# A change to a kernel

A Trainium2 kernel in raw Bass. Each change is traced through the code before it is run; then its result is given, and at the end why.

## The inputs

From the reference program:

~~~python
kernel_name = 'mk_gnn_resnorm_d1_gnn_r8_f50dca'
_drawn_inputs = setup_inputs
def setup_inputs(seed: int=0):
    np.random.seed(seed)
    _w = jnp.asarray
    def _rec_inputs():
        import jax
        import jax.numpy as jnp
        _gk = jax.random.key(seed)
        x = -0.0001006 + 1 * jax.random.normal(jax.random.fold_in(_gk, 1), (6250, 96), jnp.float32)
        src = jax.random.randint(jax.random.fold_in(_gk, 2), (100000,), 0, 6250, jnp.int32)
        dst = jnp.minimum((6250 * jax.random.uniform(jax.random.fold_in(_gk, 3), (100000,)) ** 2.0).astype(jnp.int32), 49999)
        _o = jnp.argsort(dst, stable=True)
        src = src[_o]
        dst = dst[_o]
        edge_attr_96 = 5.93493e-05 + 1.00006 * jax.random.normal(jax.random.fold_in(_gk, 11), (100000, 96), jnp.float32)
        return (x, src, dst, edge_attr_96)
    x, src, dst, edge_attr_96 = _rec_inputs()
    def _L0_gnn_setup():
        import jax, jax.numpy as jnp
        import numpy as np
        N_NODES = 6250
        N_EDGES = 100000
        IN_DIM = 96
        NUM_HEADS = 8
        HEAD_DIM = IN_DIM // NUM_HEADS
        key = jax.random.key(seed)
        ks = jax.random.split(key, 11)
        s = 1.0 / np.sqrt(IN_DIM)
        return {'x': jax.random.normal(ks[0], (N_NODES, IN_DIM), dtype=jnp.float32), 'edge_index': jax.random.randint(ks[1], (2, N_EDGES), 0, N_NODES, dtype=jnp.int64), 'edge_attr': jax.random.normal(ks[2], (N_EDGES, IN_DIM), dtype=jnp.float32), 'Wq': jax.random.normal(ks[3], (IN_DIM, IN_DIM), dtype=jnp.float32) * s, 'bq': jax.random.normal(ks[4], (IN_DIM,), dtype=jnp.float32) * s, 'Wk': jax.random.normal(ks[5], (IN_DIM, IN_DIM), dtype=jnp.float32) * s, 'bk': jax.random.normal(ks[6], (IN_DIM,), dtype=jnp.float32) * s, 'We': jax.random.normal(ks[7], (IN_DIM, IN_DIM), dtype=jnp.float32) * s, 'be': jax.random.normal(ks[8], (IN_DIM,), dtype=jnp.float32) * s, 'Wv': jax.random.normal(ks[9], (IN_DIM, IN_DIM), dtype=jnp.float32) * s, 'bv': jax.random.normal(ks[10], (IN_DIM,), dtype=jnp.float32) * s}
    _L0_gnn_all = _L0_gnn_setup()
    _L0_gnn_in = {k: v for k, v in _L0_gnn_all.items() if k in ('Wq', 'bq', 'Wk', 'bk', 'We', 'be', 'Wv', 'bv')}
    del _L0_gnn_all
    return {'x': x, 'src': src, 'dst': dst, 'edge_attr_96': edge_attr_96, 'L0_gnn_Wq': _L0_gnn_in['Wq'], 'L0_gnn_bq': _L0_gnn_in['bq'], 'L0_gnn_Wk': _L0_gnn_in['Wk'], 'L0_gnn_bk': _L0_gnn_in['bk'], 'L0_gnn_We': _L0_gnn_in['We'], 'L0_gnn_be': _L0_gnn_in['be'], 'L0_gnn_Wv': _L0_gnn_in['Wv'], 'L0_gnn_bv': _L0_gnn_in['bv']}
def setup_inputs(seed=0):
    import zlib
    import numpy as np
    out = dict(_drawn_inputs(seed))
    spreads = {}
    factors = {}
    for name, (base, spread) in spreads.items():
        noise = np.random.default_rng([zlib.crc32(name.encode()), seed]).standard_normal(out[name].shape)
        drawn = base * np.exp(spread * noise) if base else spread * noise
        out[name] = jnp.asarray(drawn.astype(out[name].dtype))
    for name, factor in factors.items():
        out[name] = (out[name] * factor).astype(out[name].dtype)
    return out
~~~

## The kernel

This version passes the check below. Parts that the changes do not touch are left out, as marked.

~~~python
import math
from contextlib import ExitStack
import numpy as np
import concourse.bass as bass
from concourse import mybir
F32 = mybir.dt.float32
BF16 = mybir.dt.bfloat16
I32 = mybir.dt.int32
U32 = mybir.dt.uint32
ALU = mybir.AluOpType
ACT = mybir.ActivationFunctionType
AX_X = mybir.AxisListType.X
P = 128
N_NODES, N_EDGES = 6250, 100000
HEADS, HEAD_DIM = 8, 12
DIM = HEADS * HEAD_DIM
SUMS = DIM + HEADS
EPS_Z, EPS_NORM, CLIP = 1e-6, 1e-5, 5.0
GROUP_TILES = 4
GROUP = GROUP_TILES * P
GROUPS = -(-N_EDGES // GROUP)
# ... lines 22 to 38 stand in the diff
SPANS = -(-(N_NODES + 1) // SPAN)
ACC_NODES = SPANS * SPAN
FINAL_TILES = 4
# ... lines 42 to 49 stand in the diff
def tiles_of(group):
    return min(GROUP_TILES, TILES - group * GROUP_TILES)
# ... lines 52 to 59 left out
def stores_of(step):
    first, n = step * FINAL_TILES, tiles_in(step)
    whole = min(n, N_NODES // P - first)
    return [(0, whole, P)] * (whole > 0) + [(whole, 1, N_NODES % P)] * (whole < n)
# ... lines 64 to 84 stand in the diff
        iota = sb("iota", [P, SPAN], F32)
        part_i = sb("part_i", [P, 1], I32)
        neg_part = sb("neg_part", [P, 1], F32)
        ident = sb("ident", [P, P], F32)
        eps_norm = sb("eps_norm", [P, 1], F32)
        sqrt_eps = sb("sqrt_eps", [P, 1], F32)
        x_both = sb("x_both", [P, TABLE_ROWS], F32)
# ... lines 92 to 108 stand in the diff
        dst_f = sb("dst_f", [P, GROUPS * GROUP_TILES], F32)
        rel_f = sb("rel_f", [P, GROUPS * GROUP_TILES], F32)
# ... lines 111 to 123 left out
        streams = sb("streams", [1, 1], F32)
# ... lines 125 to 137 stand in the diff
        acc_t = sb("acc_t", [SUMS, ACC_NODES], F32)
        rows_f = acc_t[0:PAIRS, 0:2 * GROUP].rearrange("p (j e) -> p j e", j=2)
# ... lines 140 to 146 stand in the diff
        z_eps = sb("z_eps", [P, FINAL_RING, FINAL_TILES, HEADS], F32)
        total = sb("total", [P, FINAL_RING, FINAL_TILES], F32)
        neg_mean = sb("neg_mean", [P, FINAL_RING, FINAL_TILES], F32)
        var = sb("var", [P, FINAL_RING, FINAL_TILES], F32)
# ... lines 151 to 166 stand in the diff
        l_rows = sem("l_rows")
# ... lines 168 to 170 left out
        c_ones = sem("c_ones")
        c_iota = sem("c_iota")
        c_id0 = sem("c_id0")
        c_ident = sem("c_ident")
# ... lines 175 to 187 stand in the diff
        x_kv = sem("x_kv")
# ... lines 189 to 194 left out
        e_kv = [sem(f"e_kv{i}") for i in range(KV_RING)]
        e_ea = [sem(f"e_ea{i}") for i in range(EA_RING)]
        e_rel = [sem(f"e_rel{i}") for i in range(REL_RING)]
# ... lines 198 to 204 stand in the diff
        e_kqe = sem("e_kqe")
        e_sum = sem("e_sum")
        e_clip = sem("e_clip")
        e_exp = sem("e_exp")
        e_msg = sem("e_msg")
        e_seg = sem("e_seg")
        e_acc = sem("e_acc")
# ... lines 212 to 234 left out
        f_out = [sem(f"f_out{i}") for i in range(FINAL_RING)]
        early_cols = EARLY * GROUP_TILES
        kv_store = kv_table.rearrange("(t p) d -> p t d", p=P)
        q_store = q_table.rearrange("(t p) d -> p t d", p=P)
# ... lines 239 to 246 stand in the diff
            with eng.Else():
                with eng.If(path == WINDOWED):
# ... lines 249 to 251 left out
        block = ctx.enter_context(nc.Block())
        @block.sync
# ... lines 254 to 261 stand in the diff
                    sp.dma_start(src_idx[:, early_cols:], src_cols[:, early_cols:]).then_inc(l_src, 16)
            sp.wait_ge(r_chain, 6)
# ... lines 264 to 305 stand in the diff
                for tile, n, rows in stores_of(step):
                    first = (step * FINAL_TILES + tile) * P
                    sp.dma_start(out[first:first + (n - 1) * P + rows, :].rearrange("(t p) d -> p t d", p=rows),
                                 y[0:rows, slot, tile:tile + n, :]).then_inc(f_out[slot], 16)
            def all_stored():
# ... lines 311 to 329 stand in the diff
                    store_result(step)
                all_stored()
            def general():
                for slot in range(EA_RING):
                    sp.wait_ge(e_ea[slot], 16)
                    sp.wait_ge(e_rel[slot], 16)
# ... lines 336 to 343 left out
        def _(pool):
# ... lines 345 to 357 left out
            for group in range(EARLY):
# ... lines 359 to 366 stand in the diff
                    slot = group % KV_RING
                    if group >= KV_RING:
                        pool.wait_ge(e_msg, group - KV_RING + 1)
# ... lines 370 to 377 stand in the diff
                    pool.wait_ge(g_free, group + 1)
                    cols = bass.ds(group * GROUP_TILES, GROUP_TILES)
                    nc.gpsimd.tensor_copy(g_src[:], src_idx[:, cols]).then_inc(g_idx, 1)
                    nc.gpsimd.tensor_copy(g_dst[:], dst_idx[:, cols]).then_inc(g_idx, 1)
                    pool.wait_ge(g_idx, group * 2 + 2)
                    pool.sem_inc(g_step, 1)
                    for t in range(GROUP_TILES):
# ... lines 385 to 387 left out
                        pool.indirect_dma_start(
                            g_q[:, t, :], None, q_table,
                            bass.IndirectOffsetOnAxis(ap=g_dst[:, t:t + 1], axis=0)).then_inc(g_gather, 16)
            by_path(pool, path, windowed, general)
        @block.scalar
        def _(act):
            act.dma_start(rows_i[:], dst_rows).then_inc(l_rows, 16)
# ... lines 395 to 426 stand in the diff
                tiles = slice(part * TABLE_TILES // X_PARTS, (part + 1) * TABLE_TILES // X_PARTS)
# ... lines 428 to 450 stand in the diff
                s, n = step % FINAL_RING, tiles_in(step)
                act.wait_ge(f_total, step + 1)
                nc.scalar.mul(neg_mean[:, s, 0:n], total[:, s, 0:n], -1.0 / DIM).then_inc(f_mean, 1)
# ... lines 454 to 460 left out
                nc.scalar.activation(std[:, s, 0:n], var[:, s, 0:n], ACT.Sqrt,
                                     bias=eps_norm[:], scale=1.0 / DIM).then_inc(f_std, 1)
            def normalise(step):
                s, n = step % FINAL_RING, tiles_in(step)
                act.wait_ge(f_shift, step + 1)
                for t in range(n):
                    last = nc.scalar.activation(y[:, s, t, :], h[:, s, t, :], ACT.Identity,
                                                bias=shift[:, s, t:t + 1], scale=rstd[:, s, t:t + 1])
# ... lines 469 to 475 left out
            def windowed(streamed):
                make_pick_t(0)
                make_pick_t(1)
                for group in range(GROUPS):
# ... lines 480 to 482 left out
                    part, between = divmod(group - X_PARTS_FROM, X_PARTS_EVERY)
# ... lines 484 to 491 left out
            def general():
                for part in range(X_PARTS):
                    load_x_by_node(part)
                with act.Fori(0, GROUPS) as group:
                    act.wait_ge(g_clip, group + 1)
                    nc.scalar.activation(msg[:, 0, :, DIM:SUMS], clipped[:, 0], ACT.Exp).then_inc(g_exp, 1)
                finish_nodes(range(STEPS))
# ... lines 499 to 504 stand in the diff
            nc.vector.tensor_reduce(row_min[:], rows_f, axis=AX_X, op=ALU.min).then_inc(r_chain, 1)
            nc.vector.tensor_reduce(row_max[:], rows_f, axis=AX_X, op=ALU.max).then_inc(r_chain, 1)
            dve.wait_ge(r_chain, 3)
            nc.vector.tensor_tensor(row_span[:], row_max[:], row_min[:], ALU.subtract).then_inc(r_chain, 1)
            for j in range(2):
                nc.vector.tensor_scalar(rows_rel[:, j, :], rows_f[:, j, :], row_min[:, j:j + 1], None,
                                        ALU.subtract).then_inc(r_chain, 1)
# ... lines 512 to 534 left out
            nc.vector.tensor_scalar(streams[:], room_min[:], 0.0, 1.0, ALU.is_ge, ALU.add).then_inc(r_cols, 1)
            dve.wait_ge(r_cols, 9 + STREAMED_STEPS)
            nc.vector.tensor_tensor(path_i[:], fits[:], streams[:], ALU.mult).then_inc(r_cols, 1)
            nc.vector.tensor_tensor(
                rel_f[:].rearrange("p (n t) -> p n t", t=GROUP_TILES),
                dst_f[:].rearrange("p (n t) -> p n t", t=GROUP_TILES),
                base_all[:].unsqueeze(2).to_broadcast([P, GROUPS, GROUP_TILES]), ALU.subtract).then_inc(r_cols, 1)
# ... lines 542 to 569 stand in the diff
            path = path_of(dve)
# ... lines 571 to 582 stand in the diff
                dve.wait_ge(e_kv[slot], 16 * fetched)
# ... lines 584 to 598 stand in the diff
            def sum_heads(group):
                n = tiles_of(group)
                dve.wait_ge(e_kqe, group + 1)
                nc.vector.tensor_reduce(score[:, group % 2, 0:n, :],
                                        kqe[:, group % 2, 0:n, :].rearrange("p t (h d) -> p t h d", h=HEADS),
                                        axis=AX_X, op=ALU.add).then_inc(e_sum, 1)
# ... lines 605 to 612 stand in the diff
                n = tiles_of(group)
                dve.wait_ge(e_exp, group + 1)
                m = msg[:, group % MSG_RING, 0:n, :]
                nc.vector.tensor_tensor(
                    m[:, :, 0:DIM].rearrange("p t (h d) -> p t h d", h=HEADS),
# ... lines 618 to 629 stand in the diff
                return a.rearrange("p t (h d) -> p t h d", h=HEADS)
# ... lines 631 to 657 left out
            def finish_nodes(steps):
                dve.wait_ge(l_xn, 16 * X_PARTS)
                for step in steps:
                    divide(step)
                    if step > steps[0]:
# ... lines 663 to 671 stand in the diff
                        weigh_v(group - 1)
                    if group < GROUPS:
# ... lines 674 to 690 left out
                    for step in steps_at(group, LAG_RSTD, streamed):
# ... lines 692 to 702 stand in the diff
                        done[0] += 1
                        instruction.then_inc(g_chain, 1)
                        dve.wait_ge(g_chain, group * per_group + done[0])
# ... lines 706 to 715 stand in the diff
                    then(nc.vector.tensor_reduce(score[:, 0], heads(kqe[:, 0]), axis=AX_X, op=ALU.add))
                    then(nc.vector.tensor_scalar(clipped[:, 0], score[:, 0], CLIP, -CLIP, ALU.min, ALU.max))
# ... lines 718 to 723 left out
                    for span in range(SPANS):
                        for t in range(GROUP_TILES):
                            last = nc.vector.tensor_scalar(g_pick[:, t, :], iota[:], float(span * SPAN),
# ... lines 727 to 734 left out
            by_path(dve, path, windowed, general)
# ... lines 736 to 761 stand in the diff
                    pe.wait_ge(x_copy, group - 1)
                for t in range(GROUP_TILES):
                    last = nc.tensor.transpose(ps_early_t[group % 2][0:DIM, t * P:(t + 1) * P],
                                               kv[:, group, t, 0:DIM], ident[:])
                last.then_inc(x_tr, 1)
            def early_products(group):
                pe.wait_ge(x_copy, group + 1)
                for half in range(2):
                    if 2 * group + half >= 4:
# ... lines 771 to 822 stand in the diff
                last.then_inc(e_seg, 1)
            def sums_by_node(step):
                if step >= 1:
                    pe.wait_ge(f_div, step)
                for t in range(tiles_in(step)):
                    tile = step * FINAL_TILES + t
                    last = nc.tensor.transpose(ps_node[:, t * SUMS:(t + 1) * SUMS],
# ... lines 830 to 835 stand in the diff
                    if group + 1 < GROUPS:
# ... lines 837 to 846 left out
            def general():
                with pe.Fori(0, GROUPS) as group:
                    pe.wait_ge(g_ea, group * 16 + 16)
                    for t in range(GROUP_TILES):
                        last = nc.tensor.matmul(ps_e[0][:, t * DIM:(t + 1) * DIM], ea[:, 0, t * P:(t + 1) * P],
                                                w_e, start=True, stop=True)
                    last.then_inc(g_e, 1)
                    for span in range(SPANS):
                        pe.wait_ge(g_pk, group * SPANS + (span + 1))
                        for t in range(GROUP_TILES):
                            last = nc.tensor.matmul(ps_seg[0][0:SUMS, :], msg[:, 0, t, :], g_pick[:, t, :],
# ... lines 858 to 895 left out
~~~

## The check

Each version is built for the chip and then run in the instruction-level simulator with its race detector on. The run must end, and the outputs must be finite and agree with the reference within bounds. A version can fail by a data race, a semaphore race, a deadlock, NaN or inf, wrong values, a read of memory that it has not written, or a refusal by the build. The simulator fills memory that was never written with NaN and refuses most reads of bytes that still belong to an earlier tile.

## Change 1, to the kernel above

~~~diff
--- before.py
+++ after.py
@@ -22,17 +22,16 @@
 TILES = -(-N_EDGES // P)
 EDGES_PADDED = GROUPS * GROUP
 PAIRS = GROUPS // 2
+QUAD = 4
+QUADS = GROUPS // QUAD
 WINDOW = 80
 EARLY = 8
 NODE_TILES = -(-N_NODES // P)
 TABLE_TILES = NODE_TILES + 1
 TABLE_ROWS = TABLE_TILES * P
-KV_STAGE = 10
-KV_STAGES = TABLE_TILES // KV_STAGE
-Q_STAGE = 5
-Q_STAGES = TABLE_TILES // Q_STAGE
-Q_BUFFERS = 4
-PARTS = 3
+STAGE = 10
+STAGES = TABLE_TILES // STAGE
+KVQ = 3 * DIM
 X_PARTS = 10
 X_PARTS_FROM, X_PARTS_EVERY = 2 * EARLY, 4
 SPAN = 512
@@ -42,8 +41,9 @@
 STEP_NODES = FINAL_TILES * P
 STEPS = -(-NODE_TILES // FINAL_TILES)
 FINAL_RING = 3
-KV_RING, EA_RING, REL_RING, QWIN_RING, PICK_RING, MSG_RING = 17, 3, 3, 8, 4, 3
+KV_RING, EA_RING, REL_RING, QWIN_RING, PICK_RING, MSG_RING = 17, 2, 2, 8, 4, 3
 GENERAL, WINDOWED, STREAMED = 0, 1, 2
+IN_RANGE = "the least of node numbers below N_NODES, and of N_NODES where edges are padded"
 FINISHED_AFTER = [math.ceil(GROUPS * math.sqrt((step + 1) * STEP_NODES / N_NODES)) + 1 for step in range(STEPS - 1)]
 LAG_TRANSPOSE, LAG_DIVIDE, LAG_SQUARE, LAG_RSTD, LAG_NORMALISE = 3, 4, 5, 6, 7
 STREAMED_STEPS = sum(after + LAG_NORMALISE < GROUPS for after in FINISHED_AFTER)
@@ -64,21 +64,21 @@
 def stores_before(step):
     return sum(len(stores_of(s)) for s in range(step % FINAL_RING, step, FINAL_RING))
 def build(nc, xT, x_rows, src_cols, dst_cols, dst_rows, eaT, weights, biases, ones, out):
-    assert GROUPS % 2 == 0 and TABLE_TILES % KV_STAGE == 0 and KV_STAGE % 2 == 0 and TABLE_TILES % Q_STAGE == 0
+    assert GROUPS % QUAD == 0 and TABLE_TILES % STAGE == 0 and STAGE % 2 == 0
     assert N_NODES + WINDOW <= ACC_NODES and N_NODES + P <= TABLE_ROWS + 1
     assert X_PARTS_FROM + X_PARTS * X_PARTS_EVERY < FINISHED_AFTER[0]
-    assert EA_RING == REL_RING and EARLY + 2 <= Q_STAGES and WINDOW <= P
+    assert EA_RING == REL_RING and WINDOW <= P
     assert EARLY < KV_RING and tiles_of(EARLY) == GROUP_TILES
     kv_table = nc.dram_tensor("kv_table", [TABLE_ROWS, 2 * DIM], F32).ap()
-    q_table = nc.dram_tensor("q_table", [TABLE_ROWS, PARTS * DIM], BF16).ap()
+    q_table = nc.dram_tensor("q_table", [TABLE_ROWS, DIM], F32).ap()
     rel_rows_dram = nc.dram_tensor("rel_rows_dram", [GROUPS, GROUP], BF16).ap()
     base_dram = nc.dram_tensor("base_dram", [GROUPS], F32).ap()
     span_dram = nc.dram_tensor("span_dram", [GROUPS], F32).ap()
     with ExitStack() as ctx:
         def sb(name, shape, dt):
             return ctx.enter_context(nc.sbuf_tensor(name, shape, dt))
-        def psum(name):
-            return ctx.enter_context(nc.psum_tensor(name, [P, 512], F32))
+        def two_banks(name):
+            return ctx.enter_context(nc.psum_tensor(name, [P, 2, 512], F32))
         def sem(name):
             return ctx.enter_context(nc.semaphore(name))
         iota_i = sb("iota_i", [P, SPAN], I32)
@@ -92,17 +92,18 @@
         x_t = x_both[0:DIM + 1, :]
         x_n = x_both[:, 0:TABLE_TILES * DIM].rearrange("p (t d) -> p t d", d=DIM)
         w_all = sb("w_all", [DIM + 1, 4 * DIM], F32)
-        w_kv, w_q, w_e = w_all[:, 0:2 * DIM], w_all[:, 2 * DIM:3 * DIM], w_all[:, 3 * DIM:4 * DIM]
-        q_both = sb("q_both", [P, 4, Q_STAGE, DIM], F32)
-        q_full, q_rest = q_both[:, 0:2], q_both[:, 2:4]
-        q_parts = sb("q_parts", [P, Q_BUFFERS, Q_STAGE, PARTS, DIM], BF16)
+        w_kvq, w_kv = w_all[:, 0:KVQ], w_all[:, 0:2 * DIM]
+        w_q, w_e = w_all[:, 2 * DIM:KVQ], w_all[:, KVQ:4 * DIM]
         early_t = sb("early_t", [DIM + 1, 2, GROUP], F32)
-        kv_stage = sb("kv_stage", [P, 2, KV_STAGE, 2 * DIM], F32)
-        stage_row = kv_stage[:].rearrange("p a t d -> p (a t d)")
-        results = stage_row[:, 0:2 * FINAL_RING * FINAL_TILES * DIM].rearrange(
+        node_stage = sb("node_stage", [P, 2, STAGE, KVQ], F32)
+        stage_row = node_stage[:].rearrange("p a t d -> p (a t d)")
+        result_cols, msg_cols = 2 * FINAL_RING * FINAL_TILES * DIM, MSG_RING * GROUP_TILES * SUMS
+        results = stage_row[:, 0:result_cols].rearrange(
             "p (b s t d) -> p b s t d", b=2, s=FINAL_RING, t=FINAL_TILES)
-        msg = stage_row[:, 2 * FINAL_RING * FINAL_TILES * DIM:][:, 0:MSG_RING * GROUP_TILES * SUMS].rearrange(
+        msg = stage_row[:, result_cols:][:, 0:msg_cols].rearrange(
             "p (s t c) -> p s t c", s=MSG_RING, t=GROUP_TILES)
+        pick = stage_row[:, result_cols + msg_cols:][:, 0:PICK_RING * GROUP_TILES * WINDOW].rearrange(
+            "p (s t n) -> p s t n", s=PICK_RING, t=GROUP_TILES)
         h, y = results[:, 0], results[:, 1]
         src_idx = sb("src_idx", [P, GROUPS * GROUP_TILES], U32)
         dst_idx = sb("dst_idx", [P, GROUPS * GROUP_TILES], U32)
@@ -125,13 +126,11 @@
         base_i = sb("base_i", [1, GROUPS], I32)
         path_i = sb("path_i", [1, 1], I32)
         kv = sb("kv", [P, KV_RING, GROUP_TILES, 2 * DIM], F32)
-        ea = sb("ea", [DIM + 1, EA_RING, 2 * GROUP], F32)
-        rel_bc = sb("rel_bc", [P, REL_RING, 2 * GROUP], BF16)
-        q_win = sb("q_win", [P, QWIN_RING, PARTS * DIM], BF16)
-        distance = sb("distance", [P, 2, GROUP], BF16)
-        pick_t = sb("pick_t", [P, 3, GROUP], BF16)
-        pick = q_both[:].rearrange("p b t d -> p (b t d)")[:, 0:PICK_RING * GROUP_TILES * WINDOW].rearrange(
-            "p (s t n) -> p s t n", s=PICK_RING, t=GROUP_TILES)
+        ea = sb("ea", [DIM + 1, EA_RING, QUAD * GROUP], F32)
+        rel_bc = sb("rel_bc", [WINDOW, REL_RING, QUAD * GROUP], BF16)
+        q_win = sb("q_win", [WINDOW, QWIN_RING, DIM], F32)
+        distance = sb("distance", [WINDOW, 2, GROUP], BF16)
+        pick_t = sb("pick_t", [WINDOW, 3, GROUP], F32)
         kq = sb("kq", [P, 2, GROUP_TILES, DIM], F32)
         kqe = sb("kqe", [P, 2, GROUP_TILES, DIM], F32)
         clipped = sb("clipped", [P, 2, GROUP_TILES, HEADS], F32)
@@ -140,7 +139,7 @@
         g_src = sb("g_src", [P, GROUP_TILES], U32)
         g_dst = sb("g_dst", [P, GROUP_TILES], U32)
         g_dst_f = sb("g_dst_f", [P, GROUP_TILES], F32)
-        g_q = sb("g_q", [P, GROUP_TILES, PARTS * DIM], BF16)
+        g_q = sb("g_q", [P, GROUP_TILES, DIM], F32)
         g_pick = kv[:, EARLY:].rearrange("p s t d -> p (s t d)")[:, 0:GROUP_TILES * SPAN].rearrange(
             "p (t n) -> p t n", t=GROUP_TILES)
         z_inv = sb("z_inv", [P, FINAL_RING, FINAL_TILES, HEADS], F32)
@@ -151,16 +150,13 @@
         std = sb("std", [P, FINAL_RING, FINAL_TILES], F32)
         rstd = sb("rstd", [P, FINAL_RING, FINAL_TILES], F32)
         shift = sb("shift", [P, FINAL_RING, FINAL_TILES], F32)
-        ps_e = [psum(f"ps_e{i}") for i in range(2)]
-        ps_q = [psum(f"ps_q{i}") for i in range(2)]
-        ps_seg = [psum(f"ps_seg{i}") for i in range(2)]
-        ps_node = psum("ps_node")
-        ps_dve = psum("ps_dve")
-        ps_table_kv, ps_table_q, ps_early_t = ps_e + ps_seg, ps_q, [ps_node, ps_dve]
+        ps_table = [two_banks(name) for name in ("ps_e", "ps_q", "ps_seg", "ps_last")]
+        ps_e, ps_q, ps_seg, (ps_node, ps_dve) = ([banks[:, 0, :], banks[:, 1, :]] for banks in ps_table)
+        ps_early_kv, ps_early_t = ps_e + ps_seg, [ps_node, ps_dve]
         window_iota = ps_dve[:, 0:WINDOW]
         score = ps_dve[:, 2 * P:2 * P + 2 * GROUP_TILES * HEADS].rearrange(
             "p (b t h) -> p b t h", b=2, t=GROUP_TILES)
-        l_x = [sem(f"l_x{i}") for i in range(KV_STAGES)]
+        l_x = [sem(f"l_x{i}") for i in range(STAGES)]
         l_w = sem("l_w")
         l_src_early = sem("l_src_early")
         l_src = sem("l_src")
@@ -175,13 +171,10 @@
         c_float = sem("c_float")
         c_acc = sem("c_acc")
         c_window = sem("c_window")
+        c_wq = sem("c_wq")
         t_mm = sem("t_mm")
-        t_mq = sem("t_mq")
-        t_kv = sem("t_kv")
-        t_q = sem("t_q")
-        t_rest = sem("t_rest")
-        d_kv = [sem(f"d_kv{i}") for i in range(2)]
-        d_q = [sem(f"d_q{i}") for i in range(Q_BUFFERS)]
+        t_copy = sem("t_copy")
+        d_table = [sem(f"d_table{i}") for i in range(2)]
         x_tr = sem("x_tr")
         x_copy = sem("x_copy")
         x_mm = sem("x_mm")
@@ -198,7 +191,6 @@
         e_qwin = [sem(f"e_qwin{i}") for i in range(QWIN_RING)]
         e_dist = sem("e_dist")
         e_pt = sem("e_pt")
-        e_pick = sem("e_pick")
         e_e = sem("e_e")
         e_q = sem("e_q")
         e_kq = sem("e_kq")
@@ -239,8 +231,13 @@
         def path_of(eng):
             eng.wait_ge(r_ready, 1)
             return eng.value_load(path_i[0:1, 0:1], min_val=GENERAL, max_val=STREAMED)
-        def base_of(eng, group):
-            return eng.value_load(base_i[0:1, group:group + 1], min_val=0, max_val=N_NODES)
+        def bases_of(engine, quad):
+            return nc.values_load_multi_w_load_instructions(
+                base_i[0:1, quad * QUAD:(quad + 1) * QUAD], engines=[engine], min_val=0, max_val=N_NODES,
+                skip_runtime_bounds_check_because=IN_RANGE)[1]
+        def all_tables_stored(eng):
+            for i in range(2):
+                eng.wait_ge(d_table[i], 32 * len(range(i, STAGES, 2)))
         def by_path(eng, path, windowed, general):
             with eng.If(path == STREAMED):
                 windowed(True)
@@ -254,8 +251,8 @@
         def _(sp):
             sp.dma_start(src_idx[:, 0:early_cols], src_cols[:, 0:early_cols]).then_inc(l_src_early, 16)
             sp.dma_start(w_all[0:DIM, :], weights).then_inc(l_w, 16)
-            for i in range(KV_STAGES):
-                cols = slice(i * KV_STAGE * P, (i + 1) * KV_STAGE * P)
+            for i in range(STAGES):
+                cols = slice(i * STAGE * P, (i + 1) * STAGE * P)
                 sp.dma_start(x_t[0:DIM, cols], xT[:, cols]).then_inc(l_x[i], 16)
                 if i == 0:
                     sp.dma_start(w_all[DIM:DIM + 1, :], biases).then_inc(l_w, 16)
@@ -264,42 +261,38 @@
             sp.dma_start(base_dram.rearrange("(n j) -> n j", j=2), row_min[:]).then_inc(r_store, 16)
             sp.dma_start(span_dram.rearrange("(n j) -> n j", j=2), row_span[:]).then_inc(r_store, 16)
             sp.dma_start(rel_rows_dram.rearrange("(n j) e -> n j e", j=2), rows_rel[:]).then_inc(r_rel, 16)
-            for i in range(KV_STAGES):
-                sp.wait_ge(t_kv, (i + 1) * KV_STAGE // 2)
-                sp.dma_start(kv_store[:, i * KV_STAGE:(i + 1) * KV_STAGE, :], kv_stage[:, i % 2]
-                             ).then_inc(d_kv[i % 2], 16)
+            for i in range(STAGES):
+                sp.wait_ge(t_copy, (i + 1) * STAGE // 2)
+                sp.dma_start(kv_store[:, i * STAGE:(i + 1) * STAGE, :], node_stage[:, i % 2, :, 0:2 * DIM]
+                             ).then_inc(d_table[i % 2], 16)
+                sp.dma_start(q_store[:, i * STAGE:(i + 1) * STAGE, :], node_stage[:, i % 2, :, 2 * DIM:KVQ]
+                             ).then_inc(d_table[i % 2], 16)
                 if i == 0:
                     sp.wait_ge(r_store, 32)
                     sp.dma_start(base_all[:], base_dram.rearrange("(o n) -> o n", o=1).to_broadcast([P, GROUPS])
                                  ).then_inc(r_load, 16)
                     sp.dma_start(span_row[:], span_dram.rearrange("(o n) -> o n", o=1)).then_inc(r_load, 16)
-            rel_pairs = rel_rows_dram.rearrange("(n j) e -> n (j e)", j=2)
-            def load_pair(pair):
-                slot = pair % EA_RING
-                if pair >= EA_RING:
-                    sp.wait_ge(e_e, 2 * (pair - EA_RING) + 2)
-                sp.dma_start(ea[0:DIM, slot, :], eaT[:, pair * 2 * GROUP:(pair + 1) * 2 * GROUP]
+            rel_quads = rel_rows_dram.rearrange("(n j) e -> n (j e)", j=QUAD)
+            def load_quad(quad):
+                slot = quad % EA_RING
+                if quad >= EA_RING:
+                    sp.wait_ge(e_e, QUAD * (quad - EA_RING + 1))
+                sp.dma_start(ea[0:DIM, slot, :], eaT[:, quad * QUAD * GROUP:(quad + 1) * QUAD * GROUP]
                              ).then_inc(e_ea[slot], 16)
-                slot = pair % REL_RING
-                if pair >= REL_RING:
-                    sp.wait_ge(e_dist, 2 * (pair - REL_RING) + 2)
-                sp.dma_start(rel_bc[:, slot, :], rel_pairs[pair:pair + 1, :].to_broadcast([P, 2 * GROUP])
+                if quad >= EA_RING:
+                    sp.wait_ge(e_dist, QUAD * (quad - EA_RING + 1))
+                sp.dma_start(rel_bc[:, slot, :], rel_quads[quad:quad + 1, :].to_broadcast([WINDOW, QUAD * GROUP])
                              ).then_inc(e_rel[slot], 16)
             sp.wait_ge(r_rel, 16)
-            for pair in range(EA_RING):
-                load_pair(pair)
-            for i in range(Q_STAGES):
-                sp.wait_ge(t_rest, 3 * i + 3)
-                sp.dma_start(q_store[:, i * Q_STAGE:(i + 1) * Q_STAGE, :],
-                             q_parts[:, i % Q_BUFFERS].rearrange("p t c d -> p t (c d)")
-                             ).then_inc(d_q[i % Q_BUFFERS], 16)
+            for quad in range(EA_RING):
+                load_quad(quad)
             path = path_of(sp)
-            def load_window(group):
-                base = base_of(sp, group)
-                slot = group % QWIN_RING
-                if group >= QWIN_RING:
-                    sp.wait_ge(e_q, group - QWIN_RING + 1)
-                sp.dma_start(q_win[:, slot, :], q_table[bass.ds(base, P), :]).then_inc(e_qwin[slot], 16)
+            def load_windows(quad):
+                for group, base in enumerate(bases_of(mybir.EngineType.SP, quad), quad * QUAD):
+                    slot = group % QWIN_RING
+                    if group >= QWIN_RING:
+                        sp.wait_ge(e_q, group - QWIN_RING + 1)
+                    sp.dma_start(q_win[:, slot, :], q_table[bass.ds(base, WINDOW), :]).then_inc(e_qwin[slot], 16)
             def store_result(step):
                 slot = step % FINAL_RING
                 sp.wait_ge(f_y, step + 1)
@@ -311,19 +304,17 @@
                 for slot in range(FINAL_RING):
                     sp.wait_ge(f_out[slot], 16 * sum(len(stores_of(s)) for s in range(slot, STEPS, FINAL_RING)))
             def windowed(streamed):
-                for i in range(Q_BUFFERS):
-                    sp.wait_ge(d_q[i], 16 * len(range(i, Q_STAGES, Q_BUFFERS)))
+                all_tables_stored(sp)
                 stored = 0
-                ahead = QWIN_RING - 2
-                for group in range(ahead):
-                    load_window(group)
-                for pair in range(PAIRS):
-                    if pair + EA_RING < PAIRS:
-                        load_pair(pair + EA_RING)
-                    for group in range(2 * pair + ahead, min(2 * pair + ahead + 2, GROUPS)):
-                        load_window(group)
+                load_windows(0)
+                load_windows(1)
+                for quad in range(QUADS):
+                    if quad + EA_RING < QUADS:
+                        load_quad(quad + EA_RING)
+                    if quad + 2 < QUADS:
+                        load_windows(quad + 2)
                     while (streamed and stored < STREAMED_STEPS
-                           and FINISHED_AFTER[stored] + LAG_NORMALISE < 2 * pair - 3):
+                           and FINISHED_AFTER[stored] + LAG_NORMALISE < QUAD * quad):
                         store_result(stored)
                         stored += 1
                 for step in range(stored, STEPS):
@@ -359,8 +350,7 @@
                 for t in range(GROUP_TILES):
                     gather(kv[:, group, t, 0:DIM], x_rows, group, t, e_kv[group])
             pool.wait_ge(l_src, 16)
-            for i in range(2):
-                pool.wait_ge(d_kv[i], 16 * len(range(i, KV_STAGES, 2)))
+            all_tables_stored(pool)
             path = path_of(pool)
             def windowed(streamed):
                 for group in range(EARLY, GROUPS):
@@ -370,8 +360,6 @@
                     for t in range(tiles_of(group)):
                         gather(kv[:, slot, t, :], kv_table, group, t, e_kv[slot])
             def general():
-                for i in range(Q_BUFFERS):
-                    pool.wait_ge(d_q[i], 16 * len(range(i, Q_STAGES, Q_BUFFERS)))
                 pool.wait_ge(l_dst, 16)
                 pool.wait_ge(x_kv, 2 * EARLY)
                 with pool.Fori(0, GROUPS) as group:
@@ -395,32 +383,22 @@
             act.dma_start(x_t[DIM:DIM + 1, :], ones[0:1, :]).then_inc(c_xones, 16)
             act.dma_start(dst_idx[:], dst_cols).then_inc(l_dst, 16)
             act.dma_start(early_t[DIM:DIM + 1, :, :], ones[0:1, 0:2 * GROUP]).then_inc(c_ones, 16)
-            act.dma_start(ea[DIM:DIM + 1, :, :], ones[0:1, 0:EA_RING * 2 * GROUP]).then_inc(c_ones, 16)
+            act.dma_start(ea[DIM:DIM + 1, :, :], ones[0:1, 0:EA_RING * QUAD * GROUP]).then_inc(c_ones, 16)
             for pair in range(TABLE_TILES // 2):
-                stage, t = divmod(2 * pair, KV_STAGE)
+                stage, t = divmod(2 * pair, STAGE)
                 if stage >= 2 and t == 0:
-                    act.wait_ge(d_kv[stage % 2], 16 * (stage // 2))
+                    act.wait_ge(d_table[stage % 2], 32 * (stage // 2))
                 act.wait_ge(t_mm, pair + 1)
-                nc.scalar.copy(kv_stage[:, stage % 2, t:t + 2, :],
-                               ps_table_kv[pair % 4][:, 0:4 * DIM].rearrange("p (t d) -> p t d", t=2)
-                               ).then_inc(t_kv, 1)
+                nc.scalar.copy(node_stage[:, stage % 2, t:t + 2, :], ps_table[pair % 4][:, :, 0:KVQ]
+                               ).then_inc(t_copy, 1)
             def early_kv(group):
                 for half in range(2):
                     act.wait_ge(x_mm, 2 * group + half + 1)
                     nc.scalar.copy(kv[:, group, 2 * half:2 * half + 2, :],
-                                   ps_table_kv[(2 * group + half) % 4][:, 0:4 * DIM].rearrange(
+                                   ps_early_kv[(2 * group + half) % 4][:, 0:4 * DIM].rearrange(
                                        "p (t d) -> p t d", t=2)).then_inc(x_kv, 1)
-            for stage in range(Q_STAGES):
-                act.wait_ge(t_mq, stage + 1)
-                if stage >= 2:
-                    act.wait_ge(t_rest, 3 * (stage - 2) + 1)
-                if stage >= Q_BUFFERS:
-                    act.wait_ge(d_q[stage % Q_BUFFERS], 16 * (stage // Q_BUFFERS))
-                scaled_q = ps_table_q[stage % 2][:, 0:Q_STAGE * DIM].rearrange("p (t d) -> p t d", d=DIM)
-                for q in (q_full[:, stage % 2], q_parts[:, stage % Q_BUFFERS, :, 0, :]):
-                    nc.scalar.mul(q, scaled_q, float(HEAD_DIM) ** -0.5).then_inc(t_q, 1)
-                if 0 <= stage - 2 < EARLY:
-                    early_kv(stage - 2)
+            for group in range(EARLY):
+                early_kv(group)
             act.wait_ge(c_float, 2)
             path = path_of(act)
             def load_x_by_node(part):
@@ -428,23 +406,20 @@
                 act.dma_start(x_n[:, tiles, :], x_rows.rearrange("(t p) d -> p t d", p=P)[:, tiles, :]
                               ).then_inc(l_xn, 16)
             def make_pick_t(group):
-                pair, half, n = group // 2, group % 2, tiles_of(group) * P
-                slot, b = pair % REL_RING, group % 2
-                act.wait_ge(e_rel[slot], 16 * (pair // REL_RING + 1))
-                if group >= 2:
-                    act.wait_ge(e_pt, group - 1)
-                nc.scalar.activation(distance[:, b, 0:n], rel_bc[:, slot, half * GROUP:half * GROUP + n], ACT.Abs,
-                                     bias=neg_part[:]).then_inc(e_dist, 1)
-                act.wait_ge(e_dist, group + 1)
+                quad, j, n = group // QUAD, group % QUAD, tiles_of(group) * P
+                slot, b = quad % REL_RING, group % 2
+                if j == 0:
+                    act.wait_ge(e_rel[slot], 16 * (quad // REL_RING + 1))
                 if group >= 3:
                     act.wait_ge(e_q, group - 2)
+                nc.scalar.activation(distance[:, b, 0:n], rel_bc[:, slot, j * GROUP:j * GROUP + n], ACT.Abs,
+                                     bias=neg_part[0:WINDOW, :]).then_inc(e_dist, 1)
+                act.wait_ge(e_dist, group + 1)
                 nc.scalar.activation(pick_t[:, group % 3, 0:n], distance[:, b, 0:n], ACT.Relu,
                                      bias=1.0, scale=-1.0).then_inc(e_pt, 1)
             def exponentials(group):
                 n = tiles_of(group)
                 act.wait_ge(e_clip, group + 1)
-                if group >= MSG_RING:
-                    act.wait_ge(e_seg, group - MSG_RING + 1)
                 nc.scalar.activation(msg[:, group % MSG_RING, 0:n, DIM:SUMS], clipped[:, group % 2, 0:n, :], ACT.Exp
                                      ).then_inc(e_exp, 1)
             def squares(step):
@@ -499,6 +474,8 @@
             by_path(act, path, windowed, general)
         @block.vector
         def _(dve):
+            dve.wait_ge(l_w, 32)
+            nc.vector.tensor_scalar(w_q, w_q, float(HEAD_DIM) ** -0.5, None, ALU.mult).then_inc(c_wq, 1)
             dve.wait_ge(l_rows, 16)
             nc.vector.tensor_copy(rows_f, rows_i[:]).then_inc(r_chain, 1)
             dve.wait_ge(r_chain, 1)
@@ -542,28 +519,15 @@
             dve.wait_ge(r_cols, 11 + STREAMED_STEPS)
             dve.sem_inc(r_ready, 1)
             dve.wait_ge(c_ones, 32)
-            def other_parts(stage):
-                buffer, rest = q_parts[:, stage % Q_BUFFERS], q_rest[:, stage % 2]
-                dve.wait_ge(t_q, 2 * stage + 2)
-                if stage >= 2:
-                    dve.wait_ge(t_rest, 3 * (stage - 2) + 3)
-                nc.vector.tensor_tensor(rest, q_full[:, stage % 2], buffer[:, :, 0, :], ALU.subtract
-                                        ).then_inc(t_rest, 1)
-                dve.wait_ge(t_rest, 3 * stage + 1)
-                nc.vector.tensor_copy(buffer[:, :, 1, :], rest).then_inc(t_rest, 1)
-                dve.wait_ge(t_rest, 3 * stage + 2)
-                nc.vector.tensor_tensor(buffer[:, :, 2, :], rest, buffer[:, :, 1, :], ALU.subtract
-                                        ).then_inc(t_rest, 1)
             def early_copy(group):
                 dve.wait_ge(x_tr, group + 1)
                 if group >= 2:
                     dve.wait_ge(x_mm, 2 * (group - 2) + 2)
                 nc.vector.tensor_copy(early_t[0:DIM, group % 2, :], ps_early_t[group % 2][0:DIM, :]
                                       ).then_inc(x_copy, 1)
-            for stage in range(Q_STAGES):
-                if 0 <= stage - 1 < EARLY:
-                    early_copy(stage - 1)
-                other_parts(stage)
+            for group in range(EARLY):
+                early_copy(group)
+            dve.wait_ge(x_copy, EARLY)
             nc.vector.tensor_copy(window_iota, iota[:, 0:WINDOW]).then_inc(c_window, 1)
             dve.wait_ge(c_acc, 1)
             dve.wait_ge(c_window, 1)
@@ -571,12 +535,11 @@
             def make_pick(group):
                 n = tiles_of(group)
                 if group >= PICK_RING:
-                    dve.wait_ge(e_seg, group - PICK_RING + 1)
+                    dve.wait_ge(e_acc, group - PICK_RING + 1)
                 rel = rel_f[:, group * GROUP_TILES:group * GROUP_TILES + n]
                 nc.vector.tensor_tensor(pick[:, group % PICK_RING, 0:n, :],
                                         window_iota.unsqueeze(1).to_broadcast([P, n, WINDOW]),
-                                        rel.unsqueeze(2).to_broadcast([P, n, WINDOW]), ALU.is_equal
-                                        ).then_inc(e_pick, 1)
+                                        rel.unsqueeze(2).to_broadcast([P, n, WINDOW]), ALU.is_equal)
             def k_times_q(group):
                 n, slot = tiles_of(group), group % KV_RING
                 fetched = sum(tiles_of(g) for g in range(slot, group + 1, KV_RING))
@@ -584,15 +547,12 @@
                 if group < EARLY:
                     dve.wait_ge(x_kv, 2 * group + 2)
                 dve.wait_ge(e_q, group + 1)
-                if group >= 2:
-                    dve.wait_ge(e_kqe, group - 1)
                 nc.vector.tensor_tensor(kq[:, group % 2, 0:n, :], kv[:, slot, 0:n, 0:DIM],
                                         ps_q[group % 2][:, 0:n * DIM].rearrange("p (t d) -> p t d", t=n),
                                         ALU.mult).then_inc(e_kq, 1)
             def times_e(group):
                 n = tiles_of(group)
                 dve.wait_ge(e_kq, group + 1)
-                dve.wait_ge(e_e, group + 1)
                 nc.vector.tensor_tensor(kqe[:, group % 2, 0:n, :], kq[:, group % 2, 0:n, :],
                                         ps_e[group % 2][:, 0:n * DIM].rearrange("p (t d) -> p t d", t=n),
                                         ALU.mult).then_inc(e_kqe, 1)
@@ -605,8 +565,6 @@
             def clip(group):
                 n = tiles_of(group)
                 dve.wait_ge(e_sum, group + 1)
-                if group >= 2:
-                    dve.wait_ge(e_exp, group - 1)
                 nc.vector.tensor_scalar(clipped[:, group % 2, 0:n, :], score[:, group % 2, 0:n, :],
                                         CLIP, -CLIP, ALU.min, ALU.max).then_inc(e_clip, 1)
             def weigh_v(group):
@@ -618,12 +576,12 @@
                     kv[:, group % KV_RING, 0:n, DIM:2 * DIM].rearrange("p t (h d) -> p t h d", h=HEADS),
                     m[:, :, DIM:SUMS].unsqueeze(3).to_broadcast([P, n, HEADS, HEAD_DIM]), ALU.mult
                 ).then_inc(e_msg, 1)
+            bases = {}
             def accumulate(group):
-                base = base_of(dve, group)
+                if group % QUAD == 0:
+                    bases.update(enumerate(bases_of(mybir.EngineType.DVE, group // QUAD), group))
                 dve.wait_ge(e_seg, group + 1)
-                if group:
-                    dve.wait_ge(e_acc, group)
-                window = acc_t[:, bass.ds(base, WINDOW)]
+                window = acc_t[:, bass.ds(bases[group], WINDOW)]
                 nc.vector.tensor_tensor(window, window, ps_seg[group % 2][0:SUMS, 0:WINDOW], ALU.add
                                         ).then_inc(e_acc, 1)
             def heads(a):
@@ -663,9 +621,7 @@
                         rescale(step - 1)
                 rescale(steps[-1])
             def windowed(streamed):
-                for i in range(2):
-                    dve.wait_ge(d_kv[i], 16 * len(range(i, KV_STAGES, 2)))
-                dve.wait_ge(t_rest, 3 * Q_STAGES)
+                all_tables_stored(dve)
                 make_pick(0)
                 for group in range(GROUPS + 2):
                     if group == GROUPS:
@@ -692,11 +648,10 @@
                         rescale(step)
                 finish_nodes(steps_left(streamed))
             def general():
-                for i in range(2):
-                    dve.wait_ge(d_kv[i], 16 * len(range(i, KV_STAGES, 2)))
+                all_tables_stored(dve)
                 dve.wait_ge(x_kv, 2 * EARLY)
                 dve.sem_inc(g_free, 1)
-                per_group = 8 + SPANS
+                per_group = 6 + SPANS
                 with dve.Fori(0, GROUPS) as group:
                     done = [0]
                     def then(instruction):
@@ -706,10 +661,7 @@
                     cols = bass.ds(group * GROUP_TILES, GROUP_TILES)
                     then(nc.vector.tensor_copy(g_dst_f[:], dst_f[:, cols]))
                     dve.wait_ge(g_gather, group * (32 * GROUP_TILES) + 32 * GROUP_TILES)
-                    q, part = kq[:, 1], [g_q[:, :, c * DIM:(c + 1) * DIM] for c in range(PARTS)]
-                    then(nc.vector.tensor_tensor(q, part[0], part[1], ALU.add))
-                    then(nc.vector.tensor_tensor(q, q, part[2], ALU.add))
-                    then(nc.vector.tensor_tensor(kq[:, 0], q, kv[:, 0, :, 0:DIM], ALU.mult))
+                    then(nc.vector.tensor_tensor(kq[:, 0], g_q[:], kv[:, 0, :, 0:DIM], ALU.mult))
                     dve.wait_ge(g_e, group + 1)
                     then(nc.vector.tensor_tensor(kqe[:, 0], kq[:, 0], ps_e[0][:, 0:GROUP_TILES * DIM].rearrange(
                         "p (t d) -> p t d", t=GROUP_TILES), ALU.mult))
@@ -736,26 +688,18 @@
         @block.tensor
         def _(pe):
             pe.wait_ge(c_xones, 16)
-            pe.wait_ge(l_w, 32)
+            pe.wait_ge(c_wq, 1)
             for tile in range(TABLE_TILES):
                 pair, half = divmod(tile, 2)
-                if tile % KV_STAGE == 0:
-                    pe.wait_ge(l_x[tile // KV_STAGE], 16)
+                if tile % STAGE == 0:
+                    pe.wait_ge(l_x[tile // STAGE], 16)
                 if half == 0 and pair >= 4:
-                    pe.wait_ge(t_kv, pair - 3)
-                last = nc.tensor.matmul(ps_table_kv[pair % 4][:, half * 2 * DIM:(half + 1) * 2 * DIM],
-                                        x_t[:, tile * P:(tile + 1) * P], w_kv, start=True, stop=True)
+                    pe.wait_ge(t_copy, pair - 3)
+                last = nc.tensor.matmul(ps_table[pair % 4][:, half, 0:KVQ], x_t[:, tile * P:(tile + 1) * P], w_kvq,
+                                        start=True, stop=True)
                 if half == 1:
                     last.then_inc(t_mm, 1)
             pe.wait_ge(c_ident, 1)
-            def stage_of_q(stage):
-                if stage >= 2:
-                    pe.wait_ge(t_q, 2 * (stage - 1))
-                for t in range(Q_STAGE):
-                    tile = stage * Q_STAGE + t
-                    last = nc.tensor.matmul(ps_table_q[stage % 2][:, t * DIM:(t + 1) * DIM],
-                                            x_t[:, tile * P:(tile + 1) * P], w_q, start=True, stop=True)
-                last.then_inc(t_mq, 1)
             def early_transpose(group):
                 pe.wait_ge(e_kv[group], 16 * GROUP_TILES)
                 if group >= 2:
@@ -771,52 +715,45 @@
                         pe.wait_ge(x_kv, 2 * group + half - 3)
                     for j in range(2):
                         t = 2 * half + j
-                        last = nc.tensor.matmul(ps_table_kv[(2 * group + half) % 4][:, j * 2 * DIM:(j + 1) * 2 * DIM],
+                        last = nc.tensor.matmul(ps_early_kv[(2 * group + half) % 4][:, j * 2 * DIM:(j + 1) * 2 * DIM],
                                                 early_t[:, group % 2, t * P:(t + 1) * P], w_kv,
                                                 start=True, stop=True)
                     last.then_inc(x_mm, 1)
-            for stage in range(Q_STAGES):
-                stage_of_q(stage)
-                if 0 <= stage - 1 < EARLY:
-                    early_transpose(stage - 1)
-                if stage == 2:
-                    pe.wait_ge(t_kv, TABLE_TILES // 2)
-                if 0 <= stage - 2 < EARLY:
-                    early_products(stage - 2)
+            pe.wait_ge(t_copy, TABLE_TILES // 2)
+            for group in range(EARLY + 1):
+                if group < EARLY:
+                    early_transpose(group)
+                if group >= 1:
+                    early_products(group - 1)
             pe.wait_ge(x_kv, 2 * EARLY)
-            pe.wait_ge(t_q, 2 * Q_STAGES)
             pe.wait_ge(c_ones, 32)
             path = path_of(pe)
+            def quad_loaded(quad):
+                pe.wait_ge(e_ea[quad % EA_RING], 16 * (quad // EA_RING + 1))
             def edge_features(group):
-                pair, half = group // 2, group % 2
-                slot = pair % EA_RING
-                pe.wait_ge(e_ea[slot], 16 * (pair // EA_RING + 1))
+                quad, j = group // QUAD, group % QUAD
                 if group >= 2:
                     pe.wait_ge(e_kqe, group - 1)
                 for t in range(tiles_of(group)):
-                    at = half * GROUP + t * P
-                    last = nc.tensor.matmul(ps_e[group % 2][:, t * DIM:(t + 1) * DIM], ea[:, slot, at:at + P],
+                    at = j * GROUP + t * P
+                    if t == 1:
+                        pe.wait_ge(e_qwin[group % QWIN_RING], 16 * (group // QWIN_RING + 1))
+                    last = nc.tensor.matmul(ps_e[group % 2][:, t * DIM:(t + 1) * DIM], ea[:, quad % EA_RING, at:at + P],
                                             w_e, start=True, stop=True)
                 last.then_inc(e_e, 1)
             def edge_queries(group):
                 slot = group % QWIN_RING
-                pe.wait_ge(e_qwin[slot], 16 * (group // QWIN_RING + 1))
                 pe.wait_ge(e_pt, group + 1)
-                if group >= 2:
-                    pe.wait_ge(e_kq, group - 1)
                 for t in range(tiles_of(group)):
-                    for part in range(PARTS):
-                        last = nc.tensor.matmul(ps_q[group % 2][:, t * DIM:(t + 1) * DIM],
-                                                pick_t[:, group % 3, t * P:(t + 1) * P],
-                                                q_win[:, slot, part * DIM:(part + 1) * DIM],
-                                                start=(part == 0), stop=(part == PARTS - 1))
+                    if t == 1 and group % QUAD == QUAD - 1 and group // QUAD + 1 < QUADS:
+                        quad_loaded(group // QUAD + 1)
+                    last = nc.tensor.matmul(ps_q[group % 2][:, t * DIM:(t + 1) * DIM],
+                                            pick_t[:, group % 3, t * P:(t + 1) * P], q_win[:, slot, :],
+                                            start=True, stop=True)
                 last.then_inc(e_q, 1)
             def segment_sums(group):
                 n = tiles_of(group)
-                pe.wait_ge(e_pick, group + 1)
                 pe.wait_ge(e_msg, group + 1)
-                if group >= 2:
-                    pe.wait_ge(e_acc, group - 1)
                 for t in range(n):
                     last = nc.tensor.matmul(ps_seg[group % 2][0:SUMS, 0:WINDOW], msg[:, group % MSG_RING, t, :],
                                             pick[:, group % PICK_RING, t, :], start=(t == 0), stop=(t == n - 1))
@@ -830,6 +767,7 @@
                                                acc_t[:, tile * P:(tile + 1) * P], ident[0:SUMS, 0:SUMS])
                 last.then_inc(f_tr, 1)
             def windowed(streamed):
+                quad_loaded(0)
                 edge_features(0)
                 edge_queries(0)
                 for group in range(GROUPS + 1):
~~~

### Trace

1. Hunks in order.
 - Constants: quads of 4 groups, one STAGE of 10 tiles, KVQ=288, EA and REL rings cut to 2.
 - Tables: `q_table` becomes F32 [6400, 96].
 - SBUF: `node_stage` replaces `kv_stage`, `q_both` and `q_parts`; `pick` moves into `stage_row`; `ea`, `rel_bc`, `q_win`, `distance`, `pick_t` and `g_q` are reshaped.
 - PSUM: four two-bank tensors.
 - Semaphores: `t_copy`, `d_table` and `c_wq` come in; `t_kv`, `t_q`, `t_rest`, `d_kv`, `d_q`, `t_mq` and `e_pick` go.
 - SP: combined stores, quad loads, four bases per load. Pool: waits only.
 - ACT: one copy per tile pair, early copies in a loop, fewer waits.
 - DVE: `w_q` scaled in place, `other_parts` gone, waits dropped.
 - PE: one table matmul per tile, waits moved to t==1.

2. Counts. GROUPS=196, QUADS=49, TILES=782, so `tiles_of(195)`=2. TABLE_TILES=50, STAGES=5. All new assertions hold. Changed SBUF buffers go from 65,024 to 60,416 bytes per partition, so space shrinks. `stage_row` holds 5,760 values; results 2,304 + msg 1,248 + pick 1,280 = 4,832, which fits.

3. PSUM shapes. Four tensors of 4 KiB are exactly 8 banks. `ps_table[pair % 4][:, half, 0:KVQ]` writes 288 fp32 values, 1,152 bytes, inside one bank, as the Trainium skill requires of a matmul output. The ACT copy reads [P, 2, 288] into `node_stage[:, stage % 2, t:t + 2, :]`, the same shape.

4. Weights. Can PE read an unscaled or unloaded `w_q`? DVE waits `l_w, 32`, scales all 97 rows including the bias, and increments `c_wq`; PE waits `c_wq, 1`. The columns are k, v, q, e, so `w_kvq` is right.

5. Table staging. Each stage adds 32 to `d_table[i % 2]`. ACT at stage 2 waits 32, stage 3 waits 32, stage 4 waits 64. The next store into that slot cannot be issued before ACT's copy, so no later increment can fill the count. Final waits are 96 and 64, the full totals. SP's `t_copy` waits are 5, 10, 15, 20, 25.

6. Early groups. PE waits `t_copy, 25` before transposing into `ps_node` and `ps_dve`, which the table now also uses. The order is T0, T1, P0, T2, P1, ..., P7; T2 waits `x_copy` 1, whose DVE copy needs only T0. No cycle. PE's `c_ones` wait comes after the early products, but DVE waits `c_ones, 32` before the first `early_copy`, and the products wait `x_copy`. DVE's window iota overwrites `ps_dve` after `dve.wait_ge(x_copy, EARLY)`, which covers the last read.

7. `node_stage` reuse. DVE writes `pick` after `all_tables_stored(dve)`. ACT writes `msg` after `e_clip`, itself after that wait. `x_n` overwrites `x_t` only after ACT has seen `t_mm` 25, so all matmul reads are done.

8. Quad loads. `load_quad(2)` waits `e_e` 4 and `e_dist` 4, groups 0–3; `load_quad(48)` waits 188, groups up to 187, quad 46. Both match the slot reuse. Ones take 4,096 columns; the same source fills 6,400. `rel_quads` is [49, 2048].

9. Windows. Group 8 waits `e_q` 1; group 195 waits 188. Base at most 6250 plus 80 is 6330 of 6400 rows. At quad q SP has supplied windows through 4q+11 before a result store that needs only earlier groups, so there is no circular wait. The DVE dictionary `bases` keeps runtime values for four groups; the multi-load helper's register handling is not printed, and is left as an open point.

10. PE's moved waits. `e_qwin` sits at t==1 of `edge_features(group)`; group 195 has two tiles, so t==1 exists. `quad_loaded(q+1)` sits in `edge_queries(4q+3)`. The prologue calls features then queries; the loop body is left out. In that order each wait comes before its first read.

11. Removed PSUM and `kq` waits. `edge_features(g)` still waits `e_kqe` g-1, which implies `times_e(g-2)` and `k_times_q(g-2)`. Queries follow on PE, so `ps_q` and `kq` reuse are ordered through `e_q`. `times_e` without `e_e` relies on `e_q` g+1, after the feature matmuls; the Trainium skill states that matmuls complete in program order.

12. ACT's `distance` reuse. Abs(2) overwrites the slot read by Relu(0). Between them ACT waited `e_dist` 2, Abs(1)'s increment, issued after Relu(0); the Trainium skill describes the ScalarE queue as strict FIFO, and `normalise` likewise signals only on its last activation. `pick_t` reuse has `e_q` g-2.

13. Other dropped waits. `clip(g)` overwrites what exp(g-2) read; `weigh_v(g-2)` waits `e_exp` g-1 on DVE. `segment_sums(g)` needs `pick(g)` written and accumulate(g-2) finished; `e_msg` g+1 comes from a DVE instruction after both, given accumulation two trips behind, as `range(GROUPS + 2)` suggests. The same lag puts accumulate(g-3) before clip(g), covering exp's `msg` slot.

14. `accumulate` drops `e_acc, group`, though consecutive windows overlap: DVE reads what DVE wrote one group before. Inside the loop, trip a+2 has `times_e` waiting on a `k_times_q`; an `e_kq` met between accumulates implies the earlier one finished. At the tail, weigh_v(195) opens trip 196, so accumulate(194) probably follows it. Then `e_seg` 196 alone would not order accumulate(195) after accumulate(194). Step 10 normalises at 188+7=195, so no streamed step helps at 196. The accumulate calls are in left-out lines, so this place remains unsettled.

15. Numerics and general path. F32 one-hot times F32 q needs no parts; integers below 80 are exact in BF16. `per_group` falls by two with two adds removed. Both are consistent.

16. Weighing: the table, staging and rings close by count. The riskiest access is the `acc_t` read in accumulate(195), a possible data race; in the main loop `dve.wait_ge(e_kq, group + 1)` closes it, at the tail no printed line does. No printed line proves a failure, so a pass is forecast narrowly, with a data race next.

Verdict before the run: it passes the check (chance of passing: 57 in 100).

### Result

The version failed with a data race.

~~~text
RaceCondition: Single-core race (core 0)
READ(acc_t) without proper synchronization with prior op WRITE(acc_t) which is DVE instruction #1489, but this READ is only synchronized with DVE instructions through #1488.
Prior Instruction I-16414 : DVE TensorTensor out=[dt.float32@acc_t_set:R[DVE_tmp_16417][[6656, 104], [1, 80]]] in=[dt.float32@acc_t_set:R[DVE_tmp_16417][[6656, 104], [1, 80]], dt.float32@ps_seg_set:[[1024, 104], [1, 80]]] op=AluOpType.add  update:S[e_acc]++1
Current Instruction I-16420 : DVE TensorTensor out=[dt.float32@acc_t_set:R[DVE_tmp_16423][[6656, 104], [1, 80]]] in=[dt.float32@acc_t_set:R[DVE_tmp_16423][[6656, 104], [1, 80]], dt.float32@ps_seg_set+512:[[1024, 104], [1, 80]]] op=AluOpType.add  update:S[e_acc]++1
~~~

## Trying a fix

Step 14 found it. The message ties the odd-bank accumulate, I-16420 with `ps_seg_set+512`, to the even-bank write #1489, covered only through #1488: likely groups 195 and 194. Restoring the `e_acc` wait in `accumulate` orders every overlapping pair, whatever the left-out loop does.

~~~diff
--- before.py
+++ after.py
@@ -582,4 +582,6 @@
                     bases.update(enumerate(bases_of(mybir.EngineType.DVE, group // QUAD), group))
                 dve.wait_ge(e_seg, group + 1)
+                if group:
+                    dve.wait_ge(e_acc, group)
                 window = acc_t[:, bass.ds(bases[group], WINDOW)]
                 nc.vector.tensor_tensor(window, window, ps_seg[group % 2][0:SUMS, 0:WINDOW], ALU.add
~~~

Each accumulate adds one to `e_acc`, so a wait for `group` covers exactly the earlier ones, and those are issued earlier on DVE; no cycle or count change follows. No memory is added. The report sits at the tail, so most of the run has already been checked. What remains is a fault in the final node steps or a value error hidden until now, which seems unlikely. Chance of passing: 88 in 100.

The patched version passed the check.

The run confirms that the restored `e_acc` wait cures the reported race (the patched version was not run on a chip). The wait stands before every accumulate but the first, so it gives up this one deletion of the change. Where another wait already covers the earlier add, it is redundant; the run does not tell which groups needed it. The group numbers and the loop order are inferences from left-out lines.

## Why change 1 failed

The Trainium skill's VectorE page decides: the DRAIN does not make a same-engine read-after-write safe without a semaphore. `dve.wait_ge(e_acc, group)` protected these lines before. By the input distribution the last groups advance about 64 nodes, so 80-wide windows overlap. In the skill's measured copy case the stale bytes lie at the tail of the writer's output; a chip could lose a boundary node's contribution (not run).

The trace in hindsight. Step 14 reached the place, called it unsettled, and step 16 forecast a pass. Steps 13 and 14 already drew on the printed lines of the loop. One step further, `range(GROUPS + 2)` with accumulation two trips behind puts accumulate(195) in trip 197, where no later group's `k_times_q` or `make_pick` is left to supply a wait.

Step 14's main-loop cover through `e_kq` is not shown false, and step 14 saw that it stops at the tail. Another possible cover, whose end can be computed, is `dve.wait_ge(e_acc, group - PICK_RING + 1)` in `make_pick`, whose switch from `e_seg` to `e_acc` no step examined. Which accumulates it covers before its end depends on where the loop calls `make_pick`, and those calls are in left-out lines. For pick 195 it gives 192, which leaves accumulates 193 to 195 without that cover; the message names a race for one pair only. The patched version waits in all groups after the first and so does not depend on either cover.

To carry over. When a same-engine wait is dropped because another call's wait covers it, run that other call to its last index: here the wait in `make_pick` leaves the last `PICK_RING - 1` accumulates without its cover, and each of them needs another wait that orders it after the earlier add.
